# A change to a kernel

A Trainium2 kernel in raw Bass. Each change is traced through the code before it is run; then its result is given, and at the end why.

## The inputs

From the reference program:

~~~python
kernel_name = 'mk_adaln_d2_jaxref_r8_0ae4ef'
~~~

The reference program's inputs, by name, type and shape:

~~~text
L0_attn_x: float32 [4, 1024, 128]
L0_attn_Wxproj: float32 [96, 128]
L0_attn_Wdt: float32 [1, 64]
L0_attn_bdt: float32 [1]
L0_attn_Wxs: float32 [16, 128]
L0_attn_A_log: float32 [1, 16]
L0_attn_Wout: float32 [128, 16]
L0_attn_Dp: float32 [128]
L0_ffn_Wg: float32 [16, 128]
L0_ffn_W1: float32 [16, 128, 128]
L0_ffn_b1: float32 [16, 128]
L0_ffn_W2: float32 [16, 128, 128]
L0_ffn_b2: float32 [16, 128]
L0_ffn_W3: float32 [16, 128, 128]
L0_ffn_b3: float32 [16, 128]
L0_c: float32 [4, 128]
L0_wmod: float32 [128, 768]
L1_attn_Wq: float32 [128, 128]
L1_attn_Wk: float32 [128, 128]
L1_attn_Wv: float32 [128, 128]
L1_attn_Wo: float32 [128, 128]
L1_attn_rel_emb: float32 [32, 16]
L1_ffn_ln1_w: float32 [128]
L1_ffn_ln1_b: float32 [128]
L1_ffn_q_w: float32 [128, 128]
L1_ffn_q_b: float32 [128]
L1_ffn_k_w: float32 [128, 128]
L1_ffn_k_b: float32 [128]
L1_ffn_v_w: float32 [128, 128]
L1_ffn_v_b: float32 [128]
L1_ffn_o_w: float32 [128, 128]
L1_ffn_o_b: float32 [128]
L1_ffn_ln2_w: float32 [128]
L1_ffn_ln2_b: float32 [128]
L1_ffn_router_w: float32 [128, 16]
L1_ffn_fc1_w: float32 [16, 128, 512]
L1_ffn_fc1_b: float32 [16, 512]
L1_ffn_fc2_w: float32 [16, 512, 128]
L1_ffn_fc2_b: float32 [16, 128]
L1_c: float32 [4, 128]
L1_wmod: float32 [128, 768]
~~~

## The kernel

This version passes the check below. Parts that the changes do not touch are left out, as marked.

~~~python
from contextlib import ExitStack
import concourse.bass as bass
from concourse import mybir
F32 = mybir.dt.float32
BF16 = mybir.dt.bfloat16
I32 = mybir.dt.int32
ALU = mybir.AluOpType
ACT = mybir.ActivationFunctionType
AX = mybir.AxisListType
P = 128
B, L, D = 4, 1024, 128
TOK = B * L
NT = TOK // P
TB = L // P
CH = 512
# ... lines 16 to 20 left out
E = 16
H, HD = 16, 8
# ... lines 23 to 29 left out
CAP = 2 * (TOK // E)
KEEP = 1.0 - 0.2
NEG = -1.0e30
C_ID, C_TRI, C_MA, C_MB = 0, 128, 256, 384
C_FIRST, C_SLOT, C_OH = 512, 528, 544
# ... lines 35 to 40 left out
        self.eng, self.sem, self.at, self.base = eng, sem, 0, 0
# ... lines 42 to 49 left out
def load_and_modulate(nc, k, m):
    with ExitStack() as c:
# ... lines 52 to 63 left out
        chain = nc.alloc_semaphore("mod_chain")
# ... lines 65 to 68 left out
        with nc.Block() as block:
# ... lines 70 to 79 left out
            def _(act):
                act.wait_ge(loaded, 5 * 16)
                nc.scalar.activation(cS[:], cT[:], ACT.Silu).then_inc(silu_done, 1)
                for i in range(len(k.row_of)):
                    act.wait_ge(rows_ready, i + 1)
                    nc.scalar.copy(k.row[:, i, :, :].rearrange("p b d -> p (b d)"), k.ps[:, i, :]).then_inc(rows_kept, 1)
# ... lines 86 to 121 left out
        ins = nc.vector.bn_stats(k.stats[:, t, :], src[:, t, :])
# ... lines 123 to 137 left out
def normalise(nc, k, tag, src, dst, scale_of, shift_of, loads, measured=0):
    QT = CH // P
    SLOTS = 4
    with ExitStack() as c:
        def sb(name, shape, dt=F32):
            return c.enter_context(nc.sbuf_tensor(tag + name, shape, dt))
        mean, var, rstd, dif, shift = (sb(n, [P, NT]) for n in ("mean", "var", "rstd", "dif", "shift"))
        xn = sb("xn", [P, SLOTS, QT, D])
        var_ready, sd_ready, chain, rstd_ready, dve_xn, pool_xn, turned, kept = (
            nc.alloc_semaphore(tag + n) for n in ("var_r", "sd", "chain", "rstd", "dve_xn", "pool_xn", "turned", "kept"))
        with nc.Block() as block:
            block.sync(loads)
            @block.vector
            def _(dve):
# ... lines 152 to 156 left out
                for i in range(NCH):
                    if i >= SLOTS:
                        dve.wait_ge(turned, i - SLOTS + 1)
                    for j in range(QT - 1):
                        t = i * QT + j
                        nc.vector.tensor_scalar(xn[:, i % SLOTS, j, :], src[:, t, :], col(mean, t), col(rstd, t),
                                                ALU.subtract, ALU.mult).then_inc(dve_xn, 1)
            @block.gpsimd
            def _(pool):
                pool.wait_ge(rstd_ready, 1)
                for i in range(NCH):
# ... lines 168 to 170 left out
                    nc.gpsimd.tensor_scalar(xn[:, i % SLOTS, QT - 1, :], src[:, t, :], col(mean, t), col(rstd, t),
                                            ALU.subtract, ALU.mult).then_inc(pool_xn, 1)
            @block.scalar
            def _(act):
                act.wait_ge(var_ready, 1)
                nc.scalar.activation(var[:], var[:], ACT.Sqrt).then_inc(sd_ready, 1)
                for i in range(NCH):
                    act.wait_ge(turned, i + 1)
                    b = i * CH // L
                    nc.scalar.activation(dst[:, i * CH:(i + 1) * CH], k.ps[:, i % SLOTS, :], ACT.Identity,
                                         bias=shift_of(b), scale=scale_of(b)).then_inc(kept, 1)
            @block.tensor
            def _(pe):
                for i in range(NCH):
                    if i >= SLOTS:
                        pe.wait_ge(kept, i - SLOTS + 1)
# ... lines 187 to 194 left out
def scan_sublayer(nc, k, m):
    with ExitStack() as c:
        def sb(name, shape, dt=F32):
            return c.enter_context(nc.sbuf_tensor("ss_" + name, shape, dt))
# ... lines 199 to 207 left out
        loaded, dtw, dtw_kept, proj, chain, act_done, y_ready, aready = (
            nc.alloc_semaphore("ss_" + n) for n in
# ... lines 210 to 220 left out
        with nc.Block() as block:
            @block.tensor
            def _(pe):
# ... lines 224 to 226 left out
                for i in range(4):
                    for half in range(2):
                        for b in range(B):
                            w = wdtx[:] if i == 0 else wp[:, i - 1, :]
                            at = b * L + half * CH
# ... lines 232 to 244 left out
            def _(act):
                act.wait_ge(w_ready, 2)
                nc.scalar.activation(aneg[:], col[:, 0:1], ACT.Exp).then_inc(act_done, 1)
# ... lines 248 to 250 left out
                nc.scalar.activation(e1[:], e1[:], ACT.Exp, scale=-1.0).then_inc(act_done, 1)
# ... lines 252 to 254 left out
                nc.scalar.activation(abar[:], z[:], ACT.Exp).then_inc(act_done, 1)
# ... lines 256 to 288 left out
CT = CH // P
def rank(nc, ch, v, n, before, js):
# ... lines 291 to 299 left out
    ch.eng.wait_ge(ch.sem, ch.base + ch.at)
def first_mixture(nc, k, m, by_distance):
    GR, PER, TOPG, TOPK, ROUTE = 4, E // 4, 2, 4, 2.5
    with ExitStack() as c:
        def sb(name, shape, dt=F32):
            return c.enter_context(nc.sbuf_tensor("gm_" + name, shape, dt))
# ... lines 306 to 320 left out
        (gate_in, loaded, logits, sig, chain, w_ready, w_turned, wT_ready, b2_done, y_begun, up, silu, prod, down,
         added, gated_step) = (
            nc.alloc_semaphore("gm_" + n) for n in
# ... lines 324 to 337 left out
        with nc.Block() as block:
            @block.sync
            def _(sp):
                by_distance.spread_out(sp)
                sp.wait_ge(zero_set, 2)
                sp.dma_start(k.rows_in[0:E * CAP, 0:D].rearrange("(p a) d -> p a d", p=P),
                             zero[:, 0:D].unsqueeze(1).broadcast_to([P, E * CAP // P, D])).then_inc(cleared, 16)
                sp.dma_start(k.rows_in[0:E * CAP, D:D + 1].bitcast(I32).rearrange("(p a) b -> p (a b)", p=P), m["unused_rows"],
                             allow_slow_non_contiguous=True).then_inc(cleared, 16)
                sp.dma_start(k.rows_out[0:2 * TOK, :].rearrange("(a p q) d -> p a (q d)", p=P, q=CH // D),
                             zero[:].unsqueeze(1).broadcast_to([P, 2 * TOK // (P * CH // D), CH])).then_inc(cleared, 16)
                for base in range(2):
                    last = 64 * base + ROWS
                    sp.dma_start(k.kop[last:last + 1, :, :, :].rearrange("p g a n -> p (g a) n"),
                                 row1[:].unsqueeze(1).broadcast_to([1, 2 * NG, L])).then_inc(cleared, 16)
                sp.wait_ge(cleared, (3 + 2) * 16)
            @block.tensor
            def _(pe):
                def upper(n, e, chunk):
# ... lines 357 to 359 left out
                    nc.tensor.matmul(k.ps[:, C + e % 2, :], w3[:, e, :], k.hT[:, tok], start=True, stop=True).then_inc(up, 1)
# ... lines 361 to 382 left out
                for bank, tiles in ((O, range(CT)), (G, range(CT, NT))):
                    for t in tiles:
                        ins = nc.tensor.matmul(k.ps[:, bank, t * E:(t + 1) * E], k.hT[:, t * P:(t + 1) * P], wg[:], start=True, stop=True)
                    ins.then_inc(logits, 1)
# ... lines 387 to 406 left out
            def _(act):
# ... lines 408 to 419 left out
                for i, (bank, t0, t1) in enumerate(((O, 0, CT), (G, CT, NT))):
                    act.wait_ge(logits, i + 1)
# ... lines 422 to 439 left out
            def _(dve):
                ch = Chain(dve, chain)
                def route(chunk, step):
                    tiles = bass.ds(chunk * CT, CT)
# ... lines 444 to 463 left out
                    elif step == 13:
# ... lines 465 to 467 left out
                        nc.vector.tensor_copy(w[:, tiles, :], wc[:]).then_inc(w_ready, 1)
# ... lines 469 to 512 left out
            def _(pool):
# ... lines 514 to 516 left out
                with pool.Fori(0, B) as b:
                    with pool.Fori(0, L // CH) as half:
                        chunk = b * (L // CH) + half
                        tiles = bass.ds(chunk * CT, CT)
# ... lines 521 to 523 left out
                        nc.gpsimd.tensor_tensor(gated[:], y[:, tiles, :], gate, ALU.mult).then_inc(gated_step, 1)
                        pool.wait_ge(gated_step, 2 * chunk + 2)
                        nc.gpsimd.tensor_tensor(k.x[:, tiles, :], k.x[:, tiles, :], gated[:], ALU.add).then_inc(gated_step, 1)
def attention_inputs(nc, m, a, c):
    def sb(name, shape):
        return c.enter_context(nc.sbuf_tensor(a.tag + name, shape, F32))
# ... lines 530 to 532 left out
    def loads(sp):
        sp.dma_start(a.w[:], m[a.tag + "w"]).then_inc(a.w_in, 16)
        sp.dma_start(a.bias[:], m[a.tag + "bias"]).then_inc(a.w_in, 16)
        sp.dma_start(a.vb[:], m[a.tag + "vb"].broadcast_to([P, D])).then_inc(a.w_in, 16)
        if a.causal:
            sp.dma_start(a.ob[:].rearrange("p b d -> p (b d)"), m["ca_ob"].broadcast_to([P, D])).then_inc(a.w_in, 16)
    return loads
def projection(nc, k, a):
# ... lines 541 to 551 left out
    part1, rest1, part2, rest2 = (
        [nc.alloc_semaphore(tag + f"{n}{o}") for o in "qk"] for n in ("part1_", "rest1_", "part2_", "rest2_"))
    PER = L // CH
    def part(o, n, i):
        return parts[i // PER % 3][:, o, n, i % PER * CH:(i % PER + 1) * CH]
# ... lines 557 to 587 left out
    def scalar(act):
        act.wait_ge(halved, 2)
        for i in range(NCH + 1):
            for o in range(2):
# ... lines 592 to 597 left out
                if i:
                    s = (i - 1) % SLOTS
                    act.wait_ge(rest1[o], i)
                    nc.scalar.copy(part(o, 1, i - 1), rest[:, s, o, :]).then_inc(part2[o], 1)
        for b in range(B):
            act.wait_ge(stored[b], 6 * 16)
    def gpsimd(pool):
        for i in range(NCH):
            for o in range(2):
                pool.wait_ge(part2[o], i + 1)
                nc.gpsimd.tensor_tensor(part(o, 2, i), rest[:, i % SLOTS, o, :], part(o, 1, i),
                                        ALU.subtract).then_inc(rest2[o], 1)
# ... lines 610 to 614 left out
    def vector(dve):
# ... lines 616 to 620 left out
        for i in range(NCH):
            s = i % SLOTS
            for o in range(2):
# ... lines 624 to 626 left out
                nc.vector.scalar_tensor_tensor(rest[:, s, o, :], k.ps[:, 2 * o + i % 2, :], bias[:, o:o + 1],
                                               part(o, 0, i), ALU.add, ALU.subtract).then_inc(rest1[o], 1)
# ... lines 629 to 631 left out
            row = a.vb[:].rearrange("p (t h d) -> p t h d", t=1, d=HD).broadcast_to([P, 4, H, HD])
            nc.vector.tensor_tensor(out, src, row, ALU.add).then_inc(v_kept, 1)
# ... lines 634 to 636 left out
ROWS = 6 * HD
NLOAD = 12 * 16
def load_operands(sp, k, a, b, g):
    for base in range(2):
        for o in range(2):
            row = 64 * base
            for n in (3, 2, 1):
                start = a.qk[o, g * HG + base, 3 - n if o == 0 else 0, :, bass.ds(b * L, L)]
                rows = bass.AP(start.tensor, start.offset, [[TOK, n * HD], [2 * 3 * HD * TOK, 2], [1, L]])
                slot = (k.qop, k.kop)[o][row:row + n * HD, g, :, :]
                sp.dma_start(slot, rows).then_inc(a.loads[g], 16)
                row += n * HD
def attend(nc, k, m, a):
# ... lines 650 to 658 left out
    NPAIR = HG // 2
    HB = CH // P
    def pieces():
        if not causal:
            order = ([1, 5, 2, 6, 0, 7, 3, 4], [3, 0, 6, 1, 5, 2, 7, 4])
# ... lines 664 to 673 left out
    PIECES = pieces()
    NP_ = len(PIECES)
# ... lines 676 to 679 left out
    first_of = {half: min(n for n in range(NP_) if half_of[n] == half) for half in range(2)}
    def width(n):
        i, q0, q1, at = PIECES[n][1][-1]
        return at + q1 - q0
    def near(n):
        i, q0, q1, at = PIECES[n][1][0]
# ... lines 686 to 690 left out
        for i, q0, q1, at in segs:
# ... lines 692 to 700 left out
        for var, i, s0, s1, at in cuts:
# ... lines 702 to 735 left out
    def plan():
# ... lines 737 to 771 left out
        for s in range(NU * NQ_):
# ... lines 773 to 785 left out
            values = value_cost(vn, pair)
# ... lines 787 to 816 left out
    with ExitStack() as c:
        def sb(name, shape, dt=F32):
            return c.enter_context(nc.sbuf_tensor(tag + name, shape, dt))
        def sem(name):
            return nc.alloc_semaphore(tag + name)
        qop, kop, loads, m_wo = k.qop, k.kop, a.loads, m[a.tag + "wo"]
        top = sb("top", [P, 2, 2, 2, NPAIR, HB])
# ... lines 824 to 863 left out
        with nc.Block() as block:
            @block.sync
            def _(sp):
                first.sync(sp)
                def largest(u, half):
                    b, g = where(u)
                    sp.wait_ge(a_read, turned_at[u, half] + 1)
                    for pair in range(NPAIR):
                        for base in range(2):
                            row, at = 64 * base + ROWS, (base * NPAIR + pair) * HB
                            sp.dma_start(qop[row:row + 1, g, pair, half * CH:(half + 1) * CH],
                                         negm[at:at + HB, half, :]).then_inc(mrow[g][half], 16)
# ... lines 876 to 898 left out
                def early_sums(s):
                    if s == FETCH_STEP:
# ... lines 901 to 903 left out
                        sp.dma_start(wo, m_wo.unsqueeze(1).broadcast_to([P, B, D])).then_inc(wo_in, 16)
# ... lines 905 to 949 left out
            def _(pe):
                first.tensor(pe)
                def top_turn(x):
                    u, half, t = ITEMS[x]
                    b, g = where(u)
                    slot = slot_of(x)
                    if t is None:
# ... lines 957 to 960 left out
                        nc.tensor.transpose(k.ps[0:HG * HB, slot, 0:P], top[:, 0, half, :, :, :].rearrange("p s r i -> p (s r i)"),
                                            k.cst[:, C_ID:C_ID + P]).then_inc(a_filled, 1)
# ... lines 963 to 1023 left out
                def late_turn(kind, b, half):
# ... lines 1025 to 1031 left out
                    elif kind == "back":
                        pe.wait_ge(late_read, place["turn", b, half] + 1)
# ... lines 1034 to 1074 left out
            def _(dve):
                def invert(b):
                    rows = few[0:KEPT if b == B - 1 else P, b, :]
                    dve.wait_ge(few_in[b], 16)
                    nc.vector.reciprocal(rows, rows).then_inc(inverted, 1)
                first.vector(dve)
                for x, (u, half, t) in enumerate(ITEMS):
                    b, g = where(u)
                    slot = slot_of(x)
# ... lines 1084 to 1086 left out
                    if t is None:
# ... lines 1088 to 1090 left out
                        nc.vector.tensor_scalar(negm[:, half, :], k.ps[0:HG * HB, slot, 0:P], -1.0, None, ALU.mult).then_inc(a_read, 1)
                        continue
                    pair, i, k0, k1 = t
                    nc.vector.tensor_reduce(top[:, k0 // CH, half, :, pair, i % HB], k.ps[:, slot:slot + 2, 0:k1 - k0],
                                            AX.X, ALU.max).then_inc(a_read, 1)
# ... lines 1096 to 1107 left out
                def add_rows(b, half):
# ... lines 1109 to 1112 left out
                    rows = a.dst[:, b * TB + half * HB:b * TB + (half + 1) * HB, :]
                    nc.vector.tensor_tensor(rows, rows, bank.rearrange("p (t d) -> p t d", d=D), ALU.add).then_inc(late_read, 1)
                def measure_rows(b, half):
                    dve.wait_ge(late_read, place["join", b, half] + 1)
                    measure(nc, k, a.dst, range(b * TB + half * HB, b * TB + (half + 1) * HB))
                def scale_turned(half):
                    bank = filled(place["turn", B - 1, half]).rearrange("p (n d) -> p n d", d=32)
                    nc.vector.reciprocal(inv[:], bank[:, :, HD]).then_inc(inv_ready, 1)
                    dve.wait_ge(inv_ready, half + 1)
                    nc.vector.tensor_tensor(turned[:], bank[:, :, 0:HD], inv[:].unsqueeze(2).broadcast_to([P, HB * HG, HD]),
# ... lines 1123 to 1148 left out
                else:
                    nc.vector.tensor_tensor(wo, wo, k.row[:, 1, :, :], ALU.mult).then_inc(wo_ready, 1)
# ... lines 1151 to 1173 left out
            def _(act):
# ... lines 1175 to 1183 left out
                for u in range(NU):
                    for t in range(NB_):
# ... lines 1186 to 1194 left out
                        nc.scalar.activation(ring[:, ring_of(u, n) * HG + t % HG, 0:width(n)],
                                             k.ps[:, B_BANK + bank_of(u, t), 0:width(n)], ACT.Exp).then_inc(exped, 1)
                copy_out(NU - 1, 1)
            @block.gpsimd
            def _(pool):
                first.gpsimd(pool)
                def values(u):
                    b, g = where(u)
                    src = a.v[:, b * TB:(b + 1) * TB, g * HG:(g + 1) * HG, :]
                    ins = nc.gpsimd.tensor_copy(vs[:, u % 2, 0, :, :, 0:VA], src)
                    if not causal:
                        for var, f in ((1, a.left), (2, a.right)):
                            by = f[:, g * HG:(g + 1) * HG].unsqueeze(1).unsqueeze(3).broadcast_to([P, TB, HG, VA])
                            ins = nc.gpsimd.tensor_tensor(vs[:, u % 2, var, :, :, 0:VA], src, by, ALU.mult)
                    ins.then_inc(vs_ready, 1)
                def next_values(u):
# ... lines 1211 to 1214 left out
                    values(u + 1)
                def select(u, n):
# ... lines 1217 to 1219 left out
                    for i, q0, q1, at in PIECES[n][1]:
                        if q0 == i * P:
                            w = ring[:, s:s + HG, at:at + P]
# ... lines 1223 to 1225 left out
                def weigh(u, n):
                    i, q0, q1, at = PIECES[n][1][0]
# ... lines 1228 to 1235 left out
                values(0)
                if causal:
                    for b in range(B):
                        rows = a.dst[:, b * TB:(b + 1) * TB, :]
                        nc.gpsimd.tensor_tensor(rows, rows, a.ob[:].broadcast_to([P, TB, D]), ALU.add).then_inc(ob_added, 1)
# ... lines 1241 to 1250 left out
def weight_sums(a, b, rows):
    return bass.AP(a.o.tensor, b * H * VA * L + HD * L, [[VA * L, rows // TB], [P, L // P], [1, P]])
class BiasByDistance:
    def __init__(self, nc, k, c):
        def sb(name, shape):
            return c.enter_context(nc.sbuf_tensor("rb_" + name, shape, F32))
        self.nc, self.k = nc, k
        self.near, self.left, self.right = sb("near", [P, H, NEAR]), sb("left", [P, H]), sb("right", [P, H])
        self.rel, self.top, self.strip = sb("rel", [NBK, H]), sb("top", [H, 1]), sb("strip", [H, STRIP])
        self.rel_in, self.picked, self.top_ready, self.strip_ready, self.strip_out, self.spread = (
            nc.alloc_semaphore("rb_" + n) for n in ("rel_in", "picked", "top", "strip_r", "strip_out", "spread"))
# ... lines 1262 to 1274 left out
    def pick(self, pe, bank):
        pe.wait_ge(self.rel_in, 16)
        self.nc.tensor.matmul(self.k.ps[0:H, bank, :], self.rel[:], self.k.cst[0:NBK, C_OH:C_OH + STRIP],
                              start=True, stop=True).then_inc(self.picked, 1)
    def largest(self, dve, bank):
        dve.wait_ge(self.picked, 1)
        self.nc.vector.tensor_reduce(self.top[:], self.k.ps[0:H, bank, :], AX.X, ALU.max, negate=True).then_inc(self.top_ready, 1)
    def exps(self, act, bank):
        act.wait_ge(self.top_ready, 1)
        self.nc.scalar.activation(self.strip[:], self.k.ps[0:H, bank, :], ACT.Exp, bias=self.top[:]).then_inc(self.strip_ready, 1)
def biased_attention(nc, k, m, by_distance):
# ... lines 1286 to 1288 left out
    with ExitStack() as c0:
        loads = attention_inputs(nc, m, a, c0)
        normalise(nc, k, "n2", k.x, k.hT, lambda b: k.mod[:, 1, CA, b:b + 1], lambda b: k.mod[:, 1, SA, b:b + 1], loads,
                  measured=NT - CT)
        with ExitStack() as c:
            def sb(name, shape, dt=F32):
                return c.enter_context(nc.sbuf_tensor("ba_" + name, shape, dt))
# ... lines 1296 to 1299 left out
def modulate(nc, k, tag, src, dst, row_scale, row_shift, loads):
    with ExitStack() as c:
        def sb(name, shape, dt=F32):
            return c.enter_context(nc.sbuf_tensor(tag + name, shape, dt))
        mean, var, rstd, dif, shift = (sb(n, [P, NT]) for n in ("mean", "var", "rstd", "dif", "shift"))
        var_ready, sd_ready, chain, rstd_ready, dve_plain, scaled, last_scaled = (
            nc.alloc_semaphore(tag + n) for n in ("var_r", "sd", "chain", "rstd", "dve_plain", "scaled", "last_scaled"))
        act_plain = [nc.alloc_semaphore(tag + f"act_plain{b}") for b in range(B)]
        def to_rows(eng, b, op, rows):
            d = dst[:, b * TB:(b + 1) * TB, :]
            return eng.tensor_tensor(d, d, rows[:, b:b + 1, :].broadcast_to([P, TB, D]), op)
        with nc.Block() as block:
            block.sync(loads)
            @block.vector
            def _(dve):
# ... lines 1315 to 1317 left out
                for b in range(B - 1):
                    for t in range(b * TB, b * TB + TB // 2):
                        nc.vector.tensor_scalar(dst[:, t, :], src[:, t, :], col(mean, t), col(rstd, t),
                                                ALU.subtract, ALU.mult).then_inc(dve_plain, 1)
                    dve.wait_ge(dve_plain, (b + 1) * TB // 2)
                    dve.wait_ge(act_plain[b], 1)
                    to_rows(nc.vector, b, ALU.mult, row_scale).then_inc(scaled, 1)
                    dve.wait_ge(scaled, b + 1)
                    to_rows(nc.vector, b, ALU.add, row_shift)
            @block.gpsimd
            def _(pool):
                pool.wait_ge(act_plain[B - 1], 1)
                to_rows(nc.gpsimd, B - 1, ALU.mult, row_scale).then_inc(last_scaled, 1)
                pool.wait_ge(last_scaled, 1)
                to_rows(nc.gpsimd, B - 1, ALU.add, row_shift)
            @block.scalar
            def _(act):
                act.wait_ge(var_ready, 1)
                nc.scalar.activation(var[:], var[:], ACT.Sqrt).then_inc(sd_ready, 1)
                act.wait_ge(rstd_ready, 1)
                for b in (*range(B - 2), B - 1, B - 2):
                    for t in range(b * TB + (0 if b == B - 1 else TB // 2), (b + 1) * TB):
                        ins = nc.scalar.activation(dst[:, t, :], src[:, t, :], ACT.Identity, bias=col(shift, t),
                                                   scale=col(rstd, t))
                    ins.then_inc(act_plain[b], 1)
def route(nc, k, m, r):
    with ExitStack() as c:
        def sb(name, shape, dt=F32):
            return c.enter_context(nc.sbuf_tensor("ro_" + name, shape, dt))
        wr, trash, ids = r.wr, r.trash, r.ids
        mean, var, rstd, dif, shift = (sb(n, [P, NT]) for n in ("mean", "var", "rstd", "dif", "shift"))
        var_ready, sd_ready, rstd_ready, dve_plain, act_plain = (
            nc.alloc_semaphore("ro_" + n) for n in ("var_r", "sd", "rstd", "dve_plain", "act_plain"))
# ... lines 1351 to 1359 stand in the diff
        onesb = sb("onesb", [P, P], BF16)
        loaded = r.route_in
        logits, e_ready, chain, ch_ready, counts, turned, moved = (
            nc.alloc_semaphore("ro_" + n) for n in
            ("logits", "e_ready", "chain", "ch_ready", "counts", "turned", "moved"))
        ex_go, to_ready, ids_set, copied, gated_h = (
            nc.alloc_semaphore("ro_" + n) for n in ("ex_go", "to_ready", "ids_set", "copied", "gated_h"))
        def v(t):
            return t[:].unsqueeze(2).broadcast_to([P, NT, E])
        def const(at):
            return k.cst[:, at:at + E].unsqueeze(1).broadcast_to([P, NT, E])
        def flat(t):
            return t[:].rearrange("p t e -> p (t e)")
        with nc.Block() as block:
            block.sync(r.loads)
            @block.tensor
            def _(pe):
                def turn(i):
                    if i >= 2:
                        pe.wait_ge(moved, i - 1)
                    for j in range(4):
                        t = 4 * i + j
# ... lines 1382 to 1404 stand in the diff
                for i in range(NCH + 1):
                    if i < NCH:
                        for t in range(4 * i + 1, 4 * i + 4, 2):
                            nc.scalar.activation(r.xt[:, 0, t, 0:D], r.hidden[:, t, :], ACT.Identity, bias=col(shift, t),
                                                 scale=col(rstd, t)).then_inc(act_plain, 1)
                    if i:
# ... lines 1411 to 1418 stand in the diff
                    ts = slice(b * TB, (b + 1) * TB)
                    nc.scalar.copy(r.xt[:, 1, ts, 0:D], r.xt[:, 0, ts, 0:D]).then_inc(copied, 1)
            @block.gpsimd
            def _(pool):
                pool.wait_ge(loaded, 48)
# ... lines 1424 to 1436 stand in the diff
                L_, vec = ch.link, nc.vector
                combine(nc, k, ch, mean, var, dif, var_ready)
                scales(nc, dve, ch, var, mean, rstd, shift, sd_ready, rstd_ready)
                for t in range(0, NT, 2):
                    vec.tensor_scalar(r.xt[:, 0, t, 0:D], r.hidden[:, t, :], col(mean, t), col(rstd, t),
                                      ALU.subtract, ALU.mult).then_inc(dve_plain, 1)
                L_(vec.memset(onesb[:], 1.0))
# ... lines 1444 to 1491 stand in the diff
                L_(vec.reciprocal(col2[:], col1[:]))
                L_(vec.tensor_scalar(col2[:], col2[:], KEEP, None, ALU.mult))
                vec.tensor_tensor(r.g[:], r.g[:], col2[:].unsqueeze(1).broadcast_to([P, 2, NT]), ALU.mult)
                dve.wait_ge(act_plain, NT // 2)
                for b in range(B):
                    h = r.hidden[:, b * TB:(b + 1) * TB, :]
                    xs = k.x[:, b * TB:(b + 1) * TB, :]
# ... lines 1499 to 1506 stand in the diff
    sp.dma_start(r.fc1[:, s, :], m["fc1_w"][e]).then_inc(r.first_in[s], 16)
def load_second(sp, m, r, e, s):
    sp.dma_start(r.fc2[:, s, :, :], m["fc2_w"][e]).then_inc(r.second_in[s], 16)
def experts(nc, k, m, r):
    QT, FB = CAP // P, FF // P
    with ExitStack() as c:
        def sb(name, shape, dt=F32):
            return c.enter_context(nc.sbuf_tensor("ex_" + name, shape, dt))
        fc1, fc2, b1, b2 = r.fc1, r.fc2, r.b1, r.b2
        xi = sb("xi", [P, 2, QT, D + 1])
        to = sb("to", [P, E, QT, 1], I32)
        xT = sb("xT", [P, 2, CAP])
        hh = sb("hh", [P, 2, FB, CAP])
        eo = sb("eo", [P, 2, QT, D])
        back = k.qop[:].rearrange("p g a n -> p (g a n)").bitcast(F32).rearrange("p (i n j d) -> p i n j d", i=2, n=4, j=4)
        consts_in = r.consts_in
        turned, xT_ready, up, act_done, down, eo_ready = (
            nc.alloc_semaphore("ex_" + n) for n in
            ("turned", "xT_ready", "up", "act_done", "down", "eo_ready"))
        x_in = [nc.alloc_semaphore(f"ex_x_in{s}") for s in range(2)]
        eo_out = [nc.alloc_semaphore(f"ex_eo_out{s}") for s in range(2)]
        got = [nc.alloc_semaphore(f"ex_got{s}") for s in range(4)]
        first, both, gated, summed, ids_kept, x_stored = (
            nc.alloc_semaphore("ex_" + n) for n in ("first", "both", "gated", "summed", "ids_kept", "x_stored"))
        with nc.Block() as block:
            @block.gpsimd
            def _(pool):
                for e in range(E):
                    pool.wait_ge(eo_ready, e + 1)
                    for q in range(QT):
                        nc.gpsimd.indirect_dma_start(k.rows_out, bass.IndirectOffsetOnAxis(ap=to[:, e, q, :], axis=0),
                                                     eo[:, e % 2, q, :], None).then_inc(eo_out[e % 2], 16)
                for n in range(NCH):
# ... lines 1540 to 1542 left out
                    nc.gpsimd.tensor_tensor(y, y, k.row[:, 2, b:b + 1, :].broadcast_to([P, 4, D]), ALU.mult).then_inc(gated, 1)
            @block.sync
            def _(sp):
                def rows(e, s):
                    sp.dma_start(xi[:, s, :, :], k.rows_in[bass.ds(e * CAP, CAP), :].rearrange("(q p) d -> p q d", p=P)).then_inc(x_in[s], 16)
# ... lines 1548 to 1581 left out
            def _(pe):
                def turn(e, s, n):
# ... lines 1584 to 1586 left out
                    for q in range(QT):
                        ins = nc.tensor.transpose(k.ps[:, s, q * P:(q + 1) * P], xi[:, s, q, 0:D], k.cst[:, C_ID:C_ID + P])
# ... lines 1589 to 1606 left out
                turn(0, 0, 1)
                turn(1, 1, 1)
                upper(0, 0, 1)
                turn(2, 0, 2)
                upper(1, 1, 1)
                lower(0, 0, 1)
                with pe.Fori(1, E // 2 - 1) as i:
                    turn(2 * i + 1, 1, i + 1)
                    upper(2 * i, 0, i + 1)
                    lower(2 * i - 1, 1, i)
                    turn(2 * i + 2, 0, i + 2)
                    upper(2 * i + 1, 1, i + 1)
                    lower(2 * i, 0, i + 1)
                turn(E - 1, 1, E // 2)
# ... lines 1621 to 1647 left out
            def _(dve):
                dve.wait_ge(consts_in, 32)
                def turned_in(e, s, n):
# ... lines 1651 to 1654 left out
                    nc.vector.tensor_copy(to[:, bass.ds(e, 1), :, :].rearrange("p a q b -> p (a q) b"), xi[:, s, :, D:D + 1].bitcast(I32)).then_inc(ids_kept, 1)
                    dve.wait_ge(ids_kept, e + 1)
                    nc.vector.tensor_scalar(xT[:, s, :], k.ps[:, s, :], r.ln2[:, 0:1], r.ln2[:, 1:2], ALU.mult, ALU.add).then_inc(xT_ready, 1)
                def out(e, s, n):
# ... lines 1659 to 1661 left out
                    row = b2[:, bass.ds(e, 1), :].broadcast_to([P, QT, D])
                    nc.vector.tensor_tensor(eo[:, s, :, :], k.ps[:, 6 + s, :].rearrange("p (q d) -> p q d", d=D), row, ALU.add).then_inc(eo_ready, 1)
# ... lines 1664 to 1691 left out
def causal_sublayer(nc, k, m):
# ... lines 1693 to 1695 left out
    with ExitStack() as c:
        def sb(name, shape, dt=F32):
            return c.enter_context(nc.sbuf_tensor("cs_" + name, shape, dt))
# ... lines 1699 to 1707 left out
        modulate(nc, k, "m3", k.x, h, k.row[:, 3], k.row[:, 4], norm_loads)
# ... lines 1709 to 1712 left out
        normalise(nc, k, "n4", h, k.hT, lambda b: ln1[:, 0:1], lambda b: ln1[:, 1:2], attention_loads)
# ... lines 1714 to 1721 left out
        r.to = sb("to", [P, 2, NT], I32)
        r.sent, r.x_plain = nc.alloc_semaphore("cs_sent"), nc.alloc_semaphore("cs_x_plain")
        r.g = sb("g", [P, 2, NT])
        r.wr, r.trash, r.ids = sb("wr", [P, E]), sb("trash", [P, 2, NT]), sb("ids", [P, 2, NT], I32)
# ... lines 1726 to 1729 left out
        def route_loads(sp):
            sp.dma_start(r.wr[:], m["router_w"]).then_inc(r.route_in, 16)
            sp.dma_start(r.trash[:], m["trash_rows"]).then_inc(r.route_in, 16)
            sp.dma_start(r.ids[:], m["result_rows"]).then_inc(r.route_in, 16)
            sp.dma_start(r.b1[:], m["fc1_b"]).then_inc(r.consts_in, 16)
            sp.dma_start(r.b2[:], m["fc2_b"].broadcast_to([P, E, D])).then_inc(r.consts_in, 16)
# ... lines 1736 to 1741 left out
def program(nc, m):
    with ExitStack() as c:
        def sb(name, shape, dt=F32):
            return c.enter_context(nc.sbuf_tensor(name, shape, dt))
        k = Core()
        k.ps = c.enter_context(nc.psum_tensor("ps", [P, 8, CH], F32))
        k.x = sb("x_tok", [P, NT, D])
        k.hT = sb("hT", [P, TOK])
        k.cst = sb("cst", [P, C_W])
        k.cstb = sb("cstb", [P, C_FIRST], BF16)
# ... lines 1752 to 1758 left out
        k.row = sb("row", [P, len(k.row_of), B, D])
# ... lines 1760 to 1783 left out
    for part in range(2):
# ... lines 1785 to 1858 left out
~~~

## The check

Each version is built for the chip and then run in the instruction-level simulator with its race detector on. The run must end, and the outputs must be finite and agree with the reference within bounds. A version can fail by a data race, a semaphore race, a deadlock, NaN or inf, wrong values, a read of memory that it has not written, or a refusal by the build. The simulator fills memory that was never written with NaN and refuses most reads of bytes that still belong to an earlier tile. The race detector takes semaphore waits and drains, with what follows from them, as order. Queue order serves between TensorE's matmuls and transposes, except in the row-tile case below; on another engine it does not order a compute instruction's write after an earlier compute instruction's read, whatever the distance. It also counts as data races, when nothing orders them, two engines on one PSUM bank and 32-partition quadrant, reads included; two matmuls from different row tiles of one tiling mode into one bank and quadrant; and two Pool instructions in which different Q7 cores both read or both write the same 16 partitions, the cores being counted from each operand's start partition. A wait on an engine's compute instruction covers its earlier compute instructions. Most reads of SBUF or PSUM bytes last written under another tensor's name are refused, padding included.

## Change 1, to the kernel above

~~~diff
--- before.py
+++ after.py
@@ -1351,9 +1351,11 @@
         lg, ex, l2, c1, slot, slots = (sb(n, [P, NT, E]) for n in ("lg", "ex", "l2", "c1", "slot", "slots"))
         pick = sb("pick", [P, 2, NT, E])
         pickb = sb("pickb", [P, 2, NT, E], BF16)
-        tot = sb("tot", [P, 2, E, NT])
-        inc = sb("inc", [P, 2, E, NT])
-        keep1 = sb("keep1", [P, E, NT])
+        taken = sb("taken", [P, 2, NT, E])
+        tot, inc, keep1 = (sb(n, [P, E, NT]) for n in ("tot", "inc", "keep1"))
+        totb, incb, keepb = (sb(n, [P, E, TB]) for n in ("totb", "incb", "keepb"))
+        before = sb("before", [P, 1, E])
+        LOGITS = (2, 7)
         col1, col2 = (sb(n, [P, NT]) for n in ("col1", "col2"))
         kept = sb("kept", [P, 2, NT])
         row = sb("row", [P, 2, NT])
@@ -1382,23 +1384,36 @@
                         pe.wait_ge((dve_plain, act_plain)[t % 2], t // 2 + 1)
                         ins = nc.tensor.transpose(k.ps[:, i % 2, j * P:(j + 1) * P], r.xt[:, 0, t, 0:D], k.cst[:, C_ID:C_ID + P])
                     ins.then_inc(turned, 1)
+                def count(i, b):
+                    pe.wait_ge(ch_ready, b + 1 if i == 0 else B + 1)
+                    ts = slice(b * TB, (b + 1) * TB) if i == 0 else slice(0, NT)
+                    cols = slice(ts.start * E, ts.stop * E)
+                    one = pickb[:, i, ts, :].rearrange("p t e -> p (t e)")
+                    nc.tensor.matmul(k.ps[:, 3 + i, cols], k.cstb[:, C_TRI:C_TRI + P], one, start=True, stop=True)
+                    nc.tensor.matmul(k.ps[:, 5 + i, cols], onesb[:], one, start=True, stop=True).then_inc(counts, 1)
                 turn(0)
                 pe.wait_ge(loaded, 48)
                 for i in range(NCH):
                     if i + 1 < NCH:
                         turn(i + 1)
                     pe.wait_ge(moved, i + 1)
+                    if i >= 4 and i % 2 == 0:
+                        pe.wait_ge(ex_go, i // 2 - 1)
                     for t in range(4 * i, 4 * i + 4):
-                        ins = nc.tensor.matmul(k.ps[:, 2, t * E:(t + 1) * E], k.hT[:, t * P:(t + 1) * P], wr[:], start=True, stop=True)
-                ins.then_inc(logits, 1)
-                for i in range(2):
-                    pe.wait_ge(ch_ready, i + 1)
-                    one = pickb[:, i, :, :].rearrange("p t e -> p (t e)")
-                    nc.tensor.matmul(k.ps[:, 3 + i, :], k.cstb[:, C_TRI:C_TRI + P], one, start=True, stop=True)
-                    ins = nc.tensor.matmul(k.ps[:, 5 + i, :], onesb[:], one, start=True, stop=True)
-                    ins.then_inc(counts, 1)
+                        ins = nc.tensor.matmul(k.ps[:, LOGITS[i // 2 % 2], t * E:(t + 1) * E], k.hT[:, t * P:(t + 1) * P], wr[:],
+                                               start=True, stop=True)
+                    ins.then_inc(logits, 1)
+                    if i in (3, 6):
+                        count(0, i // 3 - 1)
+                count(0, 2)
+                count(0, 3)
+                count(1, 0)
             @block.scalar
             def _(act):
+                def exps(b):
+                    ts = slice(b * TB, (b + 1) * TB)
+                    act.wait_ge(ex_go, b + 1)
+                    nc.scalar.activation(ex[:, ts, :], lg[:, ts, :], ACT.Exp).then_inc(e_ready, 1)
                 act.wait_ge(var_ready, 1)
                 nc.scalar.activation(var[:], var[:], ACT.Sqrt).then_inc(sd_ready, 1)
                 act.wait_ge(rstd_ready, 1)
@@ -1411,8 +1426,10 @@
                         act.wait_ge(turned, i)
                         nc.scalar.activation(k.hT[:, (i - 1) * CH:i * CH], k.ps[:, (i - 1) % 2, :], ACT.Identity,
                                              bias=r.ln2[:, 1:2], scale=r.ln2[:, 0:1]).then_inc(moved, 1)
-                act.wait_ge(ex_go, 1)
-                nc.scalar.activation(ex[:], lg[:], ACT.Exp).then_inc(e_ready, 1)
+                    if i in (3, 7):
+                        exps(i // 4)
+                exps(2)
+                exps(3)
                 act.wait_ge(dve_plain, NT // 2)
                 act.wait_ge(act_plain, NT // 2)
                 for b in range(B):
@@ -1424,13 +1441,14 @@
                 for i in range(2):
                     nc.gpsimd.tensor_copy(r.xt[:, i, :, D:D + 1].bitcast(I32), ids[:, i, :].unsqueeze(2)).then_inc(ids_set, 1)
                 pool.wait_ge(ids_set, 2)
-                pool.wait_ge(to_ready, 1)
-                pool.wait_ge(dve_plain, NT // 2)
-                pool.wait_ge(act_plain, NT // 2)
-                send_copies(nc, k, r, 0)
-                pool.wait_ge(to_ready, 2)
+                for b in range(B):
+                    pool.wait_ge(to_ready, b + 1)
+                    pool.wait_ge(dve_plain, (b + 1) * TB // 2)
+                    pool.wait_ge(act_plain, (b + 1) * TB // 2)
+                    send_copies(nc, k, r, 0, range(b * TB, (b + 1) * TB))
+                pool.wait_ge(to_ready, B + 1)
                 pool.wait_ge(copied, B)
-                send_copies(nc, k, r, 1)
+                send_copies(nc, k, r, 1, range(NT))
             @block.vector
             def _(dve):
                 ch = Chain(dve, chain)
@@ -1444,48 +1462,68 @@
                 L_(vec.tensor_copy(slots[:], const(C_SLOT)))
                 L_(vec.memset(keep1[:], 1.0))
                 L_(vec.memset(keep1[:, :, 0:1], 0.0))
+                L_(vec.memset(keepb[:], 1.0))
+                L_(vec.memset(keepb[:, :, 0:1], 0.0))
                 dve.wait_ge(loaded, 48)
-                dve.wait_ge(logits, 1)
-                raw = k.ps[:, 2, :].rearrange("p (t e) -> p t e", e=E)
-                L_(vec.tensor_reduce(col1[:], raw, AX.X, ALU.max))
-                vec.tensor_tensor(lg[:], raw, v(col1), ALU.subtract).then_inc(ex_go, 1)
-                dve.wait_ge(e_ready, 1)
-                L_(vec.tensor_reduce(col1[:], ex[:], AX.X, ALU.add))
-                L_(vec.reciprocal(col1[:], col1[:]))
-                L_(vec.tensor_tensor(ex[:], ex[:], v(col1), ALU.mult))
-                def first_of(values, i):
-                    L_(vec.tensor_reduce(col1[:], values, AX.X, ALU.max))
-                    L_(vec.tensor_tensor(c1[:], values, v(col1), ALU.is_equal))
-                    L_(vec.tensor_tensor(c1[:], c1[:], const(C_FIRST), ALU.mult))
-                    L_(vec.tensor_reduce(col1[:], c1[:], AX.X, ALU.max))
-                    L_(vec.tensor_tensor(pick[:, i, :, :], c1[:], v(col1), ALU.is_equal))
-                first_of(ex[:], 0)
-                vec.tensor_copy(pickb[:, 0, :, :], pick[:, 0, :, :]).then_inc(ch_ready, 1)
+                def part(t, ts):
+                    return t[:, ts, :]
+                def wide(t, ts):
+                    return t[:, ts].unsqueeze(2).broadcast_to([P, ts.stop - ts.start, E])
+                def line(t):
+                    return t.rearrange("p t e -> p (t e)")
+                def first_of(values, i, ts):
+                    top, one = col1[:, ts], part(c1, ts)
+                    order = k.cst[:, C_FIRST:C_FIRST + E].unsqueeze(1).broadcast_to([P, ts.stop - ts.start, E])
+                    L_(vec.tensor_reduce(top, values, AX.X, ALU.max))
+                    L_(vec.tensor_tensor(one, values, wide(col1, ts), ALU.is_equal))
+                    L_(vec.tensor_tensor(one, one, order, ALU.mult))
+                    L_(vec.tensor_reduce(top, one, AX.X, ALU.max))
+                    L_(vec.tensor_tensor(pick[:, i, ts, :], one, wide(col1, ts), ALU.is_equal))
+                    vec.tensor_copy(pickb[:, i, ts, :], pick[:, i, ts, :]).then_inc(ch_ready, 1)
+                def places(i, ts, turn, tot, inc, keep, carry):
+                    n = ts.stop - ts.start
+                    one, sel, at = part(c1, ts), taken[:, i, ts, :], part(slot, ts)
+                    dve.wait_ge(counts, turn)
+                    L_(vec.tensor_copy(tot, k.ps[:, 5 + i, ts.start * E:ts.stop * E].rearrange("p (t e) -> p e t", e=E)))
+                    L_(vec.tensor_tensor_scan(inc.rearrange("p e t -> p (e t)"), keep.rearrange("p e t -> p (e t)"),
+                                              tot.rearrange("p e t -> p (e t)"), 0.0, ALU.mult, ALU.add))
+                    L_(vec.tensor_tensor(one, inc.rearrange("p e t -> p t e"), tot.rearrange("p e t -> p t e"), ALU.subtract))
+                    L_(vec.tensor_tensor(one, one, k.ps[:, 3 + i, ts.start * E:ts.stop * E].rearrange("p (t e) -> p t e", e=E), ALU.add))
+                    if carry:
+                        L_(vec.tensor_tensor(one, one, before[:].broadcast_to([P, n, E]), ALU.add))
+                    L_(vec.scalar_tensor_tensor(line(sel), line(one), float(CAP) + 1.0, line(pick[:, i, ts, :]), ALU.is_lt, ALU.mult))
+                    L_(vec.scalar_tensor_tensor(line(at), line(one), -1.0, line(part(slots, ts)), ALU.add, ALU.add))
+                    L_(vec.tensor_tensor(at, at, sel, ALU.mult))
+                    L_(vec.tensor_reduce(row[:, i, ts], at, AX.X, ALU.add))
+                    L_(vec.tensor_reduce(kept[:, i, ts], sel, AX.X, ALU.add))
+                    L_(vec.tensor_scalar(kept[:, i, ts], kept[:, i, ts], -1.0, 1.0, ALU.mult, ALU.add))
+                    L_(vec.tensor_tensor(kept[:, i, ts], kept[:, i, ts], trash[:, i, ts], ALU.mult))
+                    L_(vec.tensor_tensor(row[:, i, ts], row[:, i, ts], kept[:, i, ts], ALU.add))
+                    vec.tensor_copy(r.to[:, i, ts], row[:, i, ts]).then_inc(to_ready, 1)
+                every = slice(0, NT)
+                for b in range(B):
+                    ts = slice(b * TB, (b + 1) * TB)
+                    dve.wait_ge(logits, 2 * (b + 1))
+                    raw = k.ps[:, LOGITS[b % 2], b * TB * E:(b + 1) * TB * E].rearrange("p (t e) -> p t e", e=E)
+                    L_(vec.tensor_reduce(col1[:, ts], raw, AX.X, ALU.max))
+                    vec.tensor_tensor(part(lg, ts), raw, wide(col1, ts), ALU.subtract).then_inc(ex_go, 1)
+                    dve.wait_ge(e_ready, b + 1)
+                    L_(vec.tensor_reduce(col1[:, ts], part(ex, ts), AX.X, ALU.add))
+                    L_(vec.reciprocal(col1[:, ts], col1[:, ts]))
+                    L_(vec.tensor_tensor(part(ex, ts), part(ex, ts), wide(col1, ts), ALU.mult))
+                    first_of(part(ex, ts), 0, ts)
+                    places(0, ts, b + 1, totb[:], incb[:], keepb[:], b > 0)
+                    ends = incb[:, :, TB - 1:TB].rearrange("p e a -> p a e")
+                    if b:
+                        L_(vec.tensor_tensor(before[:], before[:], ends, ALU.add))
+                    else:
+                        L_(vec.tensor_copy(before[:], ends))
+                dve.wait_ge(ex_go, B)
+                L_(vec.scalar_tensor_tensor(flat(l2), line(pick[:, 0, :, :]), NEG, flat(lg), ALU.mult, ALU.add))
+                first_of(l2[:], 1, every)
+                places(1, every, B + 1, tot[:], inc[:], keep1[:], True)
                 for i in range(2):
-                    if i:
-                        L_(vec.scalar_tensor_tensor(l2[:].rearrange("p t e -> p (t e)"), pick[:, 0, :, :].rearrange("p t e -> p (t e)"),
-                                                    NEG, lg[:].rearrange("p t e -> p (t e)"), ALU.mult, ALU.add))
-                        first_of(l2[:], 1)
-                        vec.tensor_copy(pickb[:, 1, :, :], pick[:, 1, :, :]).then_inc(ch_ready, 1)
-                    dve.wait_ge(counts, i + 1)
-                    L_(vec.tensor_copy(tot[:, i, :, :], k.ps[:, 5 + i, :].rearrange("p (t e) -> p e t", e=E)))
-                    L_(vec.tensor_tensor_scan(inc[:, i, :, :].rearrange("p e t -> p (e t)"), keep1[:].rearrange("p e t -> p (e t)"),
-                                              tot[:, i, :, :].rearrange("p e t -> p (e t)"), 0.0, ALU.mult, ALU.add))
-                    L_(vec.tensor_tensor(c1[:], inc[:, i, :, :].rearrange("p e t -> p t e"), tot[:, i, :, :].rearrange("p e t -> p t e"), ALU.subtract))
-                    L_(vec.tensor_tensor(c1[:], c1[:], k.ps[:, 3 + i, :].rearrange("p (t e) -> p t e", e=E), ALU.add))
-                    if i:
-                        L_(vec.tensor_tensor(c1[:], c1[:], inc[:, 0, :, NT - 1:NT].rearrange("p e a -> p a e").broadcast_to([P, NT, E]), ALU.add))
-                    L_(vec.scalar_tensor_tensor(flat(l2), flat(c1), float(CAP) + 1.0, pick[:, i, :, :].rearrange("p t e -> p (t e)"),
-                                                ALU.is_lt, ALU.mult))
-                    L_(vec.scalar_tensor_tensor(flat(slot), flat(c1), -1.0, flat(slots), ALU.add, ALU.add))
-                    L_(vec.tensor_tensor(slot[:], slot[:], l2[:], ALU.mult))
-                    L_(vec.tensor_reduce(row[:, i, :], slot[:], AX.X, ALU.add))
-                    L_(vec.tensor_reduce(kept[:, i, :], l2[:], AX.X, ALU.add))
-                    L_(vec.tensor_scalar(kept[:, i, :], kept[:, i, :], -1.0, 1.0, ALU.mult, ALU.add))
-                    L_(vec.tensor_tensor(kept[:, i, :], kept[:, i, :], trash[:, i, :], ALU.mult))
-                    L_(vec.tensor_tensor(row[:, i, :], row[:, i, :], kept[:, i, :], ALU.add))
-                    vec.tensor_copy(r.to[:, i, :], row[:, i, :]).then_inc(to_ready, 1)
-                    L_(vec.tensor_tensor(slot[:], ex[:], l2[:], ALU.mult))
+                    L_(vec.tensor_tensor(slot[:], ex[:], taken[:, i, :, :], ALU.mult))
                     L_(vec.tensor_reduce(r.g[:, i, :], slot[:], AX.X, ALU.add))
                 L_(vec.tensor_tensor(col1[:], r.g[:, 0, :], r.g[:, 1, :], ALU.add))
                 L_(vec.tensor_scalar(col1[:], col1[:], 1.1920929e-07, None, ALU.max))
@@ -1499,8 +1537,8 @@
                     vec.tensor_tensor(h, h, k.row[:, 2, b:b + 1, :].broadcast_to([P, TB, D]), ALU.mult).then_inc(gated_h, 1)
                     dve.wait_ge(gated_h, b + 1)
                     vec.tensor_tensor(xs, xs, h, ALU.add).then_inc(r.x_plain, 1)
-def send_copies(nc, k, r, i):
-    for t in range(NT):
+def send_copies(nc, k, r, i, tiles):
+    for t in tiles:
         nc.gpsimd.indirect_dma_start(k.rows_in, bass.IndirectOffsetOnAxis(ap=r.to[:, i, t:t + 1], axis=0),
                                      r.xt[:, i, t, :], None).then_inc(r.sent, 16)
 def load_first(sp, m, r, e, s):
~~~

### Trace

1. The diff by hunks.
 - Tensors: `taken`; `tot`, `inc`, `keep1` shrink to `[P, E, NT]`; `totb`, `incb`, `keepb`, `before`; `LOGITS = (2, 7)`.
 - PE: `count(i, b)` on banks 3+i and 5+i; logits alternate between banks 2 and 7; `logits` rises per chunk; new `ex_go` wait.
 - ACT: `exps(b)` per batch, inside and after the chunk loop.
 - Pool: `send_copies` per batch for copy 0, whole for copy 1.
 - DVE: routing per batch through `first_of` and `places`; second choice on all tiles; gates at the end.
 - `send_copies` takes `tiles`.

2. Constants: NCH = 8, NT = 32, TB = 8, E = 16, B = 4. Chunk i holds tiles 4i..4i+3 and batch b is chunks 2b, 2b+1. `LOGITS[i // 2 % 2]` gives bank 2 for i = 0,1,4,5 and bank 7 for i = 2,3,6,7. DVE reads `LOGITS[b % 2]`, columns b*128 to b*128+127. For b = 2 that is bank 2, columns 256..383, and i = 4,5 write t = 16..23, columns 256..383. Indices agree.

3. Can PE write a logits bank while DVE reads it? DVE waits `logits` 2(b+1), so b = 0 starts after chunk 1, and PE goes on to bank 7. PE returns to bank 2 at i = 4 behind `ex_go` >= 1, and to bank 7 at i = 6 behind `ex_go` >= 2. The `ex_go` increment is on the subtract, the last read of `raw`; the reduce before it is waited through `L_`. For i = 5 and 7 the earlier wait in the same pair of chunks holds, and DVE cannot begin b = 2 before `logits` 6 or b = 3 before 8. No overlap remains.

4. Banks 3 and 5 are reused each batch: can `count(0, 1)` meet the reads of `places(0, ...)` for b = 0? It waits `ch_ready` >= 2, set by b = 1's `pickb` copy, which DVE issues after the linked reads of banks 5 and 3. b = 2, 3 run alike with 3 and 4. `count(1, 0)` waits 5 and writes banks 4 and 6. `start=True` clears bits over the bank, not data, as the Trainium skill's PSUM page says, and each matmul group is a single matmul, so the other columns keep their values. Banks 0 and 1 keep their `moved` waits.

5. Deadlock? ACT at i = 3 does `moved` 3 (needs `turned` 3, from PE's pass i = 1), then `exps(0)` waits `ex_go` 1. That needs `logits` 2, hence PE passes 0 and 1, with `moved` 2: already available. PE at i = 2 needs `moved` 2 for `turn(3)`, then `moved` 3; PE at i = 3 does `turn(4)` with `moved` 3, then needs `moved` 4, which ACT gives at i = 4 after `exps(0)`. `count(0, 0)` needs `ch_ready` 1, which needs `e_ready` 1, given. DVE then gets `counts` 1.

6. The later half: PE i = 4, 5 need `moved` 5 and 6, given at ACT i = 5 and 6. PE i = 6 does `turn(7)` with `moved` 6, needs `moved` 7, given at ACT i = 7 before `exps(1)`, and `ex_go` 2, which DVE gives from `logits` 4. `exps(1)` needs the same `ex_go` 2. `count(0, 1)` then needs `ch_ready` 2 after `e_ready` 2: given. ACT i = 8 finds `turned` 8 from `turn(7)`. PE i = 7 reaches `logits` 8; `count(0, 2)`, `count(0, 3)`, `count(1, 0)` meet `ch_ready` 3, 4, 5 and give `counts` 3, 4, 5. No cycle.

7. Same-engine order on DVE. The skill's VectorE page says the DRAIN does not make a read after write safe, so each unlinked write that a later DVE instruction in this block reads needs a wait or an explicit drain. `lg` is unlinked; ACT waits `ex_go` and DVE waits `e_ready`, which also orders the next overwrite of `col1[:, ts]` after the subtract's read. All of `lg` is read again after `dve.wait_ge(ex_go, B)`. The `pickb` copy is unlinked, but `counts` follows it through PE. The `r.to` copy reads `row[:, i, ts]`, which no later instruction writes. `totb`, `incb`, `c1` and `before` pass only through linked instructions. Nothing is left unordered.

8. First writers. `before` is copied from `ends` at b = 0 and read at b = 1 behind `carry`; `keepb` is memset with `L_`; `taken[:, 0]` is filled by four batches and `taken[:, 1]` by the last call, before `ex[:] * taken[:, i]`. `onesb` is linked before any `ch_ready`. Every byte has a writer.

9. Are values the same? `incb` is a running total inside a batch, reset by `keepb[:, :, 0:1] = 0` per expert; minus `totb` it is the exclusive prefix, and `before` adds the earlier batches. After b = 3 `before` holds all first choices, as `inc[:, 0, :, NT - 1:NT]` did. `ends` is `[P, 1, E]`, matching `before`. The gates use the same masks, formerly in `l2`.

10. Operands: PSUM appears as one input per DVE instruction; `line` merges contiguous tile and expert dims; slices stay in one partition quadrant start. Pool never names PSUM. `part`, `wide` and `places` parameters shadow names only locally.

11. Pool: for batch b it waits `to_ready` b+1, `dve_plain` and `act_plain` >= 4(b+1). Even and odd tiles are produced in tile order by one engine each, four per batch, so tiles to 8b+7 are done. DVE's next `r.to` write is to other columns; `copied` writes `xt[:, 1]`, which the first loop does not read. `to_ready` ends at 5. `r.sent` still totals 64 increments of 16. Row uniqueness follows from unchanged row values.

12. Space: `taken` adds 4096 bytes, the halved `tot` and `inc` free 4096, the batch buffers add 1536 and `before` 64, a growth of 1600 bytes per partition. The total cannot be formed from printed lines.

13. The riskiest new access is PE's return to bank 2 at i = 4 while DVE reads batch logits; `pe.wait_ge(ex_go, i // 2 - 1)` closes it. The printed lines show no fault, so the forecast is a pass, with the unseen space total the remaining doubt.

Verdict before the run: it passes the check (chance of passing: 88 in 100).

### Result

The version passed the check. It also gave the right result on a Trainium2 chip.

## Why change 1 passed

A near version failed with a data race:

~~~text
PsumBankConflict: PSUM bank conflict (core 0): DVE READ(ps) and the earlier PE WRITE(ps) both use PSUM bank 2, partitions 0-31, and nothing orders them: the earlier instruction is PE instruction #9852 and engine DVE is only synchronized with PE instructions through #9844.
Prior Instruction I-23568 :  PE Matmult out=[dt.float32@ps_set+1200:[[4096, 128], [1, 16]]] in=[dt.float32@cs_wr_set:[[16, 128], [1, 16]], dt.float32@hT_set+1408:[[4096, 128], [1, 128]]] start_tensor_calc=True stop_tensor_calc=True tile_size=(128, 128) tile_position=(0, 0)  update:S[ro_logits]++1
[cut]
~~~

From that version to this one:

~~~diff
--- before.py
+++ after.py
@@ -1356,4 +1356,5 @@
         totb, incb, keepb = (sb(n, [P, E, TB]) for n in ("totb", "incb", "keepb"))
         before = sb("before", [P, 1, E])
+        LOGITS = (2, 7)
         col1, col2 = (sb(n, [P, NT]) for n in ("col1", "col2"))
         kept = sb("kept", [P, 2, NT])
@@ -1397,6 +1398,9 @@
                         turn(i + 1)
                     pe.wait_ge(moved, i + 1)
+                    if i >= 4 and i % 2 == 0:
+                        pe.wait_ge(ex_go, i // 2 - 1)
                     for t in range(4 * i, 4 * i + 4):
-                        ins = nc.tensor.matmul(k.ps[:, 2, t * E:(t + 1) * E], k.hT[:, t * P:(t + 1) * P], wr[:], start=True, stop=True)
+                        ins = nc.tensor.matmul(k.ps[:, LOGITS[i // 2 % 2], t * E:(t + 1) * E], k.hT[:, t * P:(t + 1) * P], wr[:],
+                                               start=True, stop=True)
                     ins.then_inc(logits, 1)
                     if i in (3, 6):
@@ -1501,5 +1505,5 @@
                     ts = slice(b * TB, (b + 1) * TB)
                     dve.wait_ge(logits, 2 * (b + 1))
-                    raw = k.ps[:, 2, b * TB * E:(b + 1) * TB * E].rearrange("p (t e) -> p t e", e=E)
+                    raw = k.ps[:, LOGITS[b % 2], b * TB * E:(b + 1) * TB * E].rearrange("p (t e) -> p t e", e=E)
                     L_(vec.tensor_reduce(col1[:, ts], raw, AX.X, ALU.max))
                     vec.tensor_tensor(part(lg, ts), raw, wide(col1, ts), ALU.subtract).then_inc(ex_go, 1)
~~~

The easiest place to break was PE writing a logits bank while DVE still reads it. The earlier kernel had DVE wait once, after all logits. Here `dve.wait_ge(logits, 2 * (b + 1))` releases batch 0 after chunk 1 while PE goes on.

In the near version every chunk wrote bank 2. The message names a PE write at `ps_set+1200`. With 512 columns a bank, that is bank 2, column 176, tile 11, the last matmul of chunk 2. Its `hT_set+1408` is 11 * 128, which agrees. DVE was synchronized only through #9844. The write, #9852, is eight PE instructions later, which fits `turn(3)` (four transposes), issued in the pass i = 2, and chunk 2's four matmuls. The DVE read is likely batch 0's of columns 0..127. The columns are disjoint, but the check and the PSUM page go by bank and quadrant.

Now `LOGITS[i // 2 % 2]` sends chunks 2 and 3 to bank 7 while DVE reads bank 2. On each return, `pe.wait_ge(ex_go, i // 2 - 1)` holds PE: chunk 4 until `ex_go` 1, chunk 6 until 2, and each comes from the subtract that last reads that bank. The message shows the fault of one bank with no wait; the second bank without the wait was not run.

The trace in hindsight. Step 3 decided it, with the bank map of step 2. One detail is false: step 1 says that `keep1` shrinks, but it was `[P, E, NT]` before the change too; only `tot` and `inc` are halved, as step 12 counts. Recounted: chunks 4 and 5 write columns 256..383, as batch 2 reads; `turn(4)` needs `moved` 3; `to_ready` ends at 5; `r.sent` gets 64 increments; growth is 4096 - 4096 + 1536 + 64 = 1600 bytes. Step 12 left the space total open because lines are left out; the pass settles that it fits. The pass also settles the deadlock walk of steps 5 and 6, and the chip run gave the right result.

To carry over. When a consumer is changed to read a PSUM bank batch by batch while TensorE keeps writing later batches, check by bank and quadrant, not by column, that the next writes go to another bank and that each return to a bank waits for its last read.
